# A change to a kernel

A Trainium2 kernel in raw Bass for eight cores. Each change is traced through the code before it is run; then its result is given, and at the end why.

## The reference

~~~python
import numpy as np
import jax
import jax.numpy as jnp
def _softmax(x, axis=-1):
    return jax.nn.softmax(x, axis=axis)
def _gelu(x):
    return jax.nn.gelu(x, approximate=True)
def _silu(x):
    return jax.nn.silu(x)
def _sigmoid(x):
    return jax.nn.sigmoid(x)
def _layernorm(x, axis=-1, eps=1e-05):
    m = jnp.mean(x, axis=axis, keepdims=True)
    v = jnp.var(x, axis=axis, keepdims=True)
    return (x - m) / jnp.sqrt(v + eps)
def _scatter_add(tgt, idx, src, axis=0):
    return tgt.at[idx].add(src)
def _segment_sum(src, seg, n):
    return jax.ops.segment_sum(src, seg, n)
kernel_name = 'mk_recurrent_d1_jaxref_r8_1d55e1'
def setup_inputs(seed: int=0):
    np.random.seed(seed)
    _w = jnp.asarray
    def _L0_attn_setup():
        import jax, jax.numpy as jnp
        import numpy as np
        B, L, D, H = (2, 256, 128, 16)
        Dh = D // H
        key = jax.random.key(seed)
        kx, kq, kk, kv, ko = jax.random.split(key, 5)
        scale = 1.0 / np.sqrt(D)
        return {'x': jax.random.normal(kx, (B, L, D), dtype=jnp.float32), 'Wq': jax.random.normal(kq, (D, H, Dh), dtype=jnp.float32) * scale, 'Wk': jax.random.normal(kk, (D, H, Dh), dtype=jnp.float32) * scale, 'Wv': jax.random.normal(kv, (D, H, Dh), dtype=jnp.float32) * scale, 'Wout': jax.random.normal(ko, (H, Dh, D), dtype=jnp.float32) * (1.0 / np.sqrt(D))}
    _L0_attn_in = _L0_attn_setup()
    def _L0_ffn_setup():
        import jax, jax.numpy as jnp
        import numpy as np
        DIM = 128
        HIDDEN = 384
        SCALE = 1.0 / 127.0
        def _dequant(w_int, dtype):
            return w_int.astype(dtype) * jnp.asarray(SCALE, dtype)
        key = jax.random.key(seed)
        k_x, k_g, k_u, k_d = jax.random.split(key, 4)
        x = jax.random.normal(k_x, (4, 256, DIM), dtype=jnp.float32)
        w_gate = jax.random.randint(k_g, (HIDDEN, DIM), -127, 128, dtype=jnp.int32)
        w_up = jax.random.randint(k_u, (HIDDEN, DIM), -127, 128, dtype=jnp.int32)
        w_down = jax.random.randint(k_d, (DIM, HIDDEN), -127, 128, dtype=jnp.int32)
        return {'x': x, 'w_gate': w_gate, 'w_up': w_up, 'w_down': w_down}
    _L0_ffn_in = _L0_ffn_setup()
    _d = {'L0_attn_x': _L0_attn_in['x'], 'L0_attn_Wq': _L0_attn_in['Wq'], 'L0_attn_Wk': _L0_attn_in['Wk'], 'L0_attn_Wv': _L0_attn_in['Wv'], 'L0_attn_Wout': _L0_attn_in['Wout'], 'L0_ffn_w_gate': _L0_ffn_in['w_gate'], 'L0_ffn_w_up': _L0_ffn_in['w_up'], 'L0_ffn_w_down': _L0_ffn_in['w_down']}
    _x0 = _d['L0_attn_x']
    _d['L0_attn_x'] = jax.random.normal(jax.random.fold_in(jax.random.key(seed), 1), (16, 512, 128), dtype=_x0.dtype)
    del _x0
    return _d
def reference(L0_attn_x, L0_attn_Wq, L0_attn_Wk, L0_attn_Wv, L0_attn_Wout, L0_ffn_w_gate, L0_ffn_w_up, L0_ffn_w_down):
    def _L0_attn_ref(x, Wq, Wk, Wv, Wout):
        import jax, jax.numpy as jnp
        import numpy as np
        B, L, D, H = (2, 256, 128, 16)
        Dh = D // H
        q = jnp.einsum('bld,dhe->blhe', x, Wq)
        k = jnp.einsum('bld,dhe->blhe', x, Wk)
        v = jnp.einsum('bld,dhe->blhe', x, Wv)
        a = jnp.einsum('bqhd,bkhd->bhqk', q, k) / Dh ** 0.5
        Lq = x.shape[1]
        mask = jnp.tril(jnp.ones((1, 1, Lq, Lq), dtype=jnp.bool_))
        NEG_INF = jnp.finfo(jnp.float32).min
        a = jnp.where(mask, a, NEG_INF)
        a = jax.nn.softmax(a, axis=-1)
        o = jnp.einsum('bhqk,bkhd->bqhd', a, v)
        return jnp.einsum('blhe,hed->bld', o, Wout)
    def _L0_ffn_ref(x, w_gate, w_up, w_down):
        import jax, jax.numpy as jnp
        import numpy as np
        DIM = 128
        HIDDEN = 384
        SCALE = 1.0 / 127.0
        def _dequant(w_int, dtype):
            return w_int.astype(dtype) * jnp.asarray(SCALE, dtype)
        wg = _dequant(w_gate, x.dtype)
        wu = _dequant(w_up, x.dtype)
        wd = _dequant(w_down, x.dtype)
        gate = jnp.einsum('bsd,hd->bsh', x, wg)
        up = jnp.einsum('bsd,hd->bsh', x, wu)
        h = jax.nn.silu(gate) * up
        return jnp.einsum('bsh,dh->bsd', h, wd)
    x = L0_attn_x
    xn = _layernorm(x, axis=-1)
    s = _L0_attn_ref(xn, L0_attn_Wq, L0_attn_Wk, L0_attn_Wv, L0_attn_Wout)
    g = _silu(_L0_ffn_ref(xn, L0_ffn_w_gate, L0_ffn_w_up, L0_ffn_w_down))
    x = x + s * g
    return x
_drawn_inputs = setup_inputs
def setup_inputs(seed=0):
    import zlib
    import numpy as np
    out = dict(_drawn_inputs(seed))
    spreads = {}
    factors = {}
    for name, (base, spread) in spreads.items():
        noise = np.random.default_rng([zlib.crc32(name.encode()), seed]).standard_normal(out[name].shape)
        drawn = base * np.exp(spread * noise) if base else spread * noise
        out[name] = jnp.asarray(drawn.astype(out[name].dtype))
    for name, factor in factors.items():
        out[name] = (out[name] * factor).astype(out[name].dtype)
    return out
~~~

## The kernel

This version passes the check below. Parts that the changes do not touch are left out, as marked.

~~~python
from contextlib import ExitStack
import concourse.bass as bass
from concourse import mybir
F32 = mybir.dt.float32
BF16 = mybir.dt.bfloat16
I32 = mybir.dt.int32
ACT = mybir.ActivationFunctionType
ALU = mybir.AluOpType
AXIS_X = mybir.AxisListType.X
CORES = 8
BATCHES, L, D, H = 16, 512, 128, 16
NB = BATCHES // CORES
E = D // H
HID = 384
T = L // 128
HC = HID // 128
SL = H // 2
QUARTERS = 4
N_Q = NB * QUARTERS
PAIRS = [(0, 0), (0, 1), (1, 0), (1, 1), (0, 2), (2, 0)]
MAX_ROW, MAX_STEP = 6, 32
G = 64
GROUPS = L // G
MASKED = -3.0e38
MINUS_ONES = -1.0058441162109375
# ... lines 26 to 32 stand in the diff
TILES = [([7], slice(7, 8)), ([6, 0], slice(6, 8)), ([5, 1], slice(5, 8, 2)), ([4, 2], slice(4, 8, 3)), ([3], slice(3, 4))]
# ... lines 34 to 56 stand in the diff
    count = {}
    for word in text.split():
        word, _, where = word.partition("@")
        word, _, reader = word.partition("!")
        kind = word.rstrip("0123456789.")
        if len(kind) < len(word):
            b, _, c = word[len(kind):].partition(".")
# ... lines 64 to 67 left out
        if kind == "row":
            where = "ab"[name[1] % 2]
        if reader:
            READER[name] = reader
        yield name, where or ("r" if kind in IN_RING else "")
IN_RING = ("key", "mx", "on", "oT", "out", "xT", "v", "gate", "up", "down")
ORDER = list(parse(ORDER_TEXT))
def before(kind):
    seen = [0]
    for name, _ in ORDER:
# ... lines 78 to 83 stand in the diff
    for name, where in ORDER:
        if not where:
            continue
        if where == "r":
            where, turn = f"r{turn % RING}", turn + 1
        bank_of[name] = where
        before[name] = [last[w] for w in ((where + "0", where + "1") if name[0] == "row" else (where,)) if w in last]
        for w in ((where + "0", where + "1") if name[0] == "row" else (where,)):
            last[w] = name
    return bank_of, before, last
BANK, IN_BANK_BEFORE, LAST_IN_BANK = make_banks()
def build(nc, x, wq, wk, wv, wout, wg, wu, wd, out):
    ctx = ExitStack()
    with ctx:
        def sb(name, shape, dt=F32):
            return ctx.enter_context(nc.sbuf_tensor(name, shape, dt))
        def pb(name, banks=1):
            return ctx.enter_context(nc.psum_tensor(name, [128, banks, 512], F32))
        def sem(name):
            return ctx.enter_context(nc.semaphore(name))
        wqk_sb = [sb("wq_sb", [128, D]), sb("wk_sb", [128, D])]
        wv_sb, wo_sb = sb("wv_sb", [128, D]), sb("wo_sb", [128, D])
        wg_int, wu_int = sb("wg_int", [128, HID], I32), sb("wu_int", [128, HID], I32)
        wd_int = sb("wd_int", [128, HC, D], I32)
# ... lines 108 to 113 stand in the diff
        xT = [sb(f"xT{b}", [128, L]) for b in range(NB)]
        stats = [sb(f"stats{b}", [128, T, 6]) for b in range(NB)]
        moments = [sb(f"moments{b}", [128, T, 2]) for b in range(NB)]
        var_e, rstd, newt = ([sb(f"{n}{b}", [128, T]) for b in range(NB)] for n in ("var_e", "rstd", "newt"))
        parts = [sb(f"parts{b}", [128, 2, 3, L], BF16) for b in range(NB)]
        rest = [sb(f"rest{b}", [128, 2, L]) for b in range(NB)]
        stack = [sb(f"stack{b}", [128, 2 * SL, L], BF16) for b in range(NB)]
        v_cols = [sb(f"v_cols{b}", [128, T, 2, 2, 4, 32]) for b in range(NB)]
        rowmax = sb("rowmax", [128, 2, 2, GROUPS])
        max_parts = sb("max_parts", [128, 2, 2, 2, GROUPS], BF16)
        mT_sb = sb("mT_sb", [32, 2, 128], BF16)
        probs = [sb(f"probs{n}", [128, UNITS, L]) for n in range(2)]
        o_ev = [sb(f"o_ev{n}", [128, L]) for n in range(2)]
        rden = [sb(f"rden{n}", [128, T, 8]) for n in range(2)]
        o_norm = [sb(f"o_norm{b}", [128, T, 2, 8, E]) for b in range(NB)]
        oT = [sb(f"oT{b}", [128, L]) for b in range(NB)]
        gate_s = [sb(f"gate_s{b}", [128, HC, L]) for b in range(NB)]
        hT = [sb(f"hT{b}", [128, HC, L]) for b in range(NB)]
        tanh_f = sb("tanh_f", [128, L])
        g_out = [sb(f"g_out{b}", [128, L]) for b in range(NB)]
        y_sb = [sb(f"y_sb{b}", [128, L]) for b in range(NB)]
        s1 = [pb(f"s1_{n}", 2) for n in range(2)]
        s2 = [pb(f"s2_{n}") for n in range(RING)]
        ov_bank = pb("ov")
        ov = ov_bank[:, 0, :]
        bank = {"a0": s1[0][:, 0, :], "a1": s1[0][:, 1, :], "b0": s1[1][:, 0, :], "b1": s1[1][:, 1, :],
# ... lines 140 to 145 stand in the diff
        ln_step = sem("ln_step")
        xhat = [sem(f"xhat{b}_ready") for b in range(NB)]
# ... lines 148 to 154 stand in the diff
        silu_done, up_out, h_done, tf_done = (sem(n) for n in ("silu_done", "up_out", "h_done", "tf_done"))
        g_done = [sem(f"g{b}_done") for b in range(NB)]
        rden_done, on_ready, sg_done, stored = (sem(n) for n in ("rden_done", "on_ready", "sg_done", "stored"))
        oT_out = [sem(f"oT_out{q}") for q in range(len(OUTS))]
        y_done = [sem(f"y{q}_done") for q in range(len(OUTS))]
        full = {n: sem(f"{n}_full") for n in ("xT", "qk", "v", "gate", "up", "down", "mx", "on", "oT", "out")}
        def number(name):
            kind, b, c = (*name, 0)[:3]
            return {"qk": 2 * b + c, "xT": 2 * b + c, "gate": HC * b + c, "up": HC * b + c}.get(kind, b) + 1
        def await_full(eng, name):
            eng.wait_ge(full[name[0]], number(name))
            return bank[BANK[name]]
        def read_out(name):
            if name[0] == "xT":
                return xT_out[name[2]], name[1] + 1
            if name[0] in ("mx", "oT", "down"):
                return {"mx": mT_out, "oT": oT_out, "down": g_done}[name[0]][name[1]], 1
            return {"qk": r1_done, "v": v_out, "gate": silu_done, "up": up_out,
                    "on": on_ready, "out": sg_done, "row": s1_red, "key": exp_done}[name[0]], number(name)
        def split_max(engine, waits, n):
            waits.wait_ge(s1_red, N_T * (n + 1))
            if n >= 2:
                waits.wait_ge(full["mx"], n - 1)
            engine.tensor_copy(max_parts[:, n % 2, :, 0, :], rowmax[:, n % 2]).then_inc(max_split, 1)
            waits.wait_ge(max_split, 2 * n + 1)
            engine.tensor_tensor(max_parts[:, n % 2, :, 1, :], rowmax[:, n % 2], max_parts[:, n % 2, :, 0, :],
                                 ALU.subtract).then_inc(max_split, 1)
        def copy_max(copy, waits, n):
            src = await_full(waits, ("mx", n))
            if n >= 2:
                waits.wait_ge(m_in[n % 2], 32 * (n // 2))
            copy(mT_sb[:, n % 2, :], src[0:32, 0:128]).then_inc(mT_out[n], 1)
        def copy_ov(copy, waits, name):
            half, t0, t1 = NORMS[name[1]]
            waits.wait_ge(pv_done, ATTENDS_BEFORE[name])
            if half >= 2:
                waits.wait_ge(full["on"], half - 1)
            copy(o_ev[half % 2][:, 128 * t0:128 * t1], ov[:, 128 * t0:128 * t1]).then_inc(ov_out, 1)
        def copy_oT(copy, waits, q):
            b, t0, t1 = OUTS[q]
            src = await_full(waits, ("oT", q))
            copy(oT[b][:, 128 * t0:128 * t1], src[:, 128 * t0:128 * t1]).then_inc(oT_out[q], 1)
        def split_mid(copy, waits, b, u):
            waits.wait_ge(r1_done, 2 * b + u + 1)
            copy(parts[b][:, u, 1, :], rest[b][:, u, :]).then_inc(mid_out[b][u], 1)
        def split_lo(engine, waits, b, u):
# ... lines 201 to 218 stand in the diff
            b, t0, t1 = OUTS[q]
            eng.wait_ge(y_done[q], 1)
            eng.dma_start(tokens(out, b)[:, t0:t1, :],
                          y_sb[b][:, :].rearrange("p (t d) -> p t d", t=T)[:, t0:t1, :]).then_inc(stored, 16)
        block = ctx.enter_context(nc.Block())
        @block.sync
        def _(sp):
            sp.dma_start(x_nat[0][:, 0:T // 2, :], tokens(x, 0)[:, 0:T // 2, :]).then_inc(x_in, 16)
# ... lines 227 to 242 stand in the diff
                for d in range(2):
# ... lines 244 to 258 stand in the diff
            nc.gpsimd.memset(ident[:, :], 1.0).then_inc(ident_set, 1)
            pool.wait_ge(ident_set, 1)
            nc.gpsimd.affine_select(out=ident[:, :], in_=ident[:, :], compare_op=ALU.is_equal, fill=0.0,
                                    base=0, pattern=[[1, 128]], channel_multiplier=-1).then_inc(ident_ready, 1)
            nc.gpsimd.memset(blocks_of(0, 1), MINUS_ONES).then_inc(k_set[0], 1)
            nc.gpsimd.memset(diag_f[:, :], 0.0).then_inc(ident_set, 1)
            pool.wait_ge(ident_ready, 1)
            nc.gpsimd.tensor_copy(ident_b[:, :], ident[:, :]).then_inc(identb_ready, 1)
            pool.wait_ge(ident_set, 2)
            pool.wait_ge(identb_ready, 1)
            for side in range(2):
                rows = diag_f[G * side:G * side + G, :]
                last = nc.gpsimd.affine_select(out=rows, in_=rows, compare_op=ALU.is_ge, fill=MASKED,
                                               base=0, pattern=[[-1, G]], channel_multiplier=1)
# ... lines 273 to 278 stand in the diff
                cols = v_cols[b][:, :, :, :, :, :].rearrange("p t f s c m -> p (t f) s c m")
                nc.gpsimd.memset(cols[:, :, 0, :, E:E + 1], 1.0)
                nc.gpsimd.memset(cols[:, :, 1, :, 16 + E:16 + E + 1], 1.0).then_inc(v_set[b], 1)
            def hidden(b, c):
                n = HC * b + c + 1
                pool.wait_ge(silu_done, n)
                pool.wait_ge(up_out, n)
                nc.gpsimd.tensor_tensor(hT[b][:, c, :], hT[b][:, c, :], gate_s[b][:, c, :], ALU.mult).then_inc(h_done, 1)
            def mask(n, r):
                pool.wait_ge(exp_done, UNITS * n + 2 * r + 2)
                pair = probs[n % 2][:, 2 * r:2 * r + 2, :].rearrange("p u (n c) -> p u n c", c=128)
                if r < 2:
                    blocks = [pair[:, :, 0, :]]
                elif r < 4:
                    blocks = [pair[:, 0, 0::3, :], pair[:, 1, 0::3, :]]
                else:
                    blocks = [pair[:, :, :, :].rearrange("p u n c -> p (u n) c")[:, 0::2, :]]
                for part in blocks:
# ... lines 297 to 302 stand in the diff
                if kind == "row":
                    n, t = divmod(b, N_T)
                    if t == N_T - 1 and n < N_Q - 1:
# ... lines 306 to 332 stand in the diff
                return nc.scalar.activation(dst, src, ACT.Copy)
            act.dma_start(x_nat[0][:, T // 2:T, :], tokens(x, 0)[:, T // 2:T, :]).then_inc(x_in, 16)
            act.dma_start(wg_int[:, :], wg[:, :]).then_inc(w_gu, 16)
            act.dma_start(wu_int[:, :], wu[:, :]).then_inc(w_gu, 16)
            act.dma_start(wv_sb[:, :], wv[:, :]).then_inc(w_v, 16)
            act.dma_start(wd_int[:, :, :], wd.rearrange("(c p) d -> p c d", p=128)).then_inc(w_d, 16)
# ... lines 339 to 341 left out
            def read(name):
                kind, b = name[0], name[1]
                if kind == "xT" and name[2] == 0:
                    copy(xT[b][:, 0:L // 2], await_full(act, name)[:, 0:L // 2]).then_inc(xT_out[0], 1)
                elif kind == "mx":
                    if READER.get(name) != "v":
                        copy_max(copy, act, b)
                elif kind == "ev":
                    if READER.get(name) != "v":
                        copy_ov(copy, act, name)
                elif kind == "tab":
                    nc.scalar.activation(spare[:, :], ident[:, 0:2], ACT.Exp)
                elif kind == "v":
                    src = await_full(act, name).rearrange("p (g c s e) -> p g s c e", c=4, s=2, e=E)
                    act.wait_ge(v_set[b], 2)
                    dst = v_cols[b][:, :, :, :, :, :].rearrange("p t f s c m -> p (t f) s c m")
                    copy(dst[:, :, 0, :, 0:E], src[:, :, 0])
                    copy(dst[:, :, 1, :, 16:16 + E], src[:, :, 1]).then_inc(v_out, 1)
# ... lines 360 to 365 left out
                elif kind == "down":
                    src = await_full(act, name)
                    if b and READER.get(("down", 0)) != "s":
                        act.wait_ge(g_done[0], 1)
                    nc.scalar.activation(tanh_f[:, :], src, ACT.Tanh, scale=0.5).then_inc(tf_done, 1)
                elif kind == "hi":
                    copy(parts[b][:, name[2], 0, :], await_full(act, ("qk", b, name[2]))).then_inc(hi_out, 1)
                elif kind == "mid":
                    if READER.get(name) != "p":
                        split_mid(copy, act, b, name[2])
                elif kind == "gu":
                    act.wait_ge(w_gu, 32)
                    nc.scalar.activation(wg_f[:, :], wg_int[:, :], ACT.Copy, scale=SCALE)
                    nc.scalar.activation(wu_f[:, :], wu_int[:, :], ACT.Copy, scale=SCALE).then_inc(gu_scaled, 1)
                elif kind == "wd":
                    act.wait_ge(w_d, 16)
                    nc.scalar.activation(wd_f[:, :, :], wd_int[:, :, :], ACT.Copy, scale=SCALE).then_inc(wd_scaled, 1)
                elif kind == "oT":
                    if READER.get(name) != "v":
                        copy_oT(copy, act, b)
            def exponent(n, i):
                m = UNITS * n + i
                if i == 0 and n >= 2:
                    act.wait_ge(pv_done, N_A * (n - 1))
                act.wait_ge(s2_full, m + 1)
                nc.scalar.activation(probs[n % 2][:, i, :], bank[BANK["key", m]], ACT.Exp,
                                     scale=float(E) ** -0.5).then_inc(exp_done, 1)
            for name, _ in ORDER:
                if name[0] == "key":
# ... lines 395 to 401 stand in the diff
            steps = 0
            def chained(instruction):
                nonlocal steps
                steps += 1
                instruction.then_inc(ln_step, 1)
                dve.wait_ge(ln_step, steps)
            def normalise(b):
                dve.wait_ge(x1_in if b else x_in, 16 if b else 32)
                for t in range(T):
                    last = nc.vector.bn_stats(stats[b][:, t, :], x_nat[b][:, t, :])
                chained(last)
                for t in range(T):
                    last = nc.vector.bn_aggr(moments[b][:, t, :], stats[b][:, t, :])
                chained(last)
                v, y, w = var_e[b], rstd[b], newt[b]
                chained(nc.vector.tensor_scalar(v[:, :], moments[b][:, :, 1], EPS, None, ALU.add))
                chained(nc.vector.tensor_scalar(y[:, :].bitcast(I32), v[:, :].bitcast(I32),
                                                -0.5, float(0x5F3759DF), ALU.mult, ALU.add))
                chained(nc.vector.tensor_tensor(w[:, :], y[:, :], y[:, :], ALU.mult))
                chained(nc.vector.scalar_tensor_tensor(w[:, :], w[:, :], ROOT_K, v[:, :], ALU.mult, ALU.mult))
                chained(nc.vector.scalar_tensor_tensor(w[:, :], w[:, :], ROOT_A, w[:, :], ALU.add, ALU.mult))
                chained(nc.vector.scalar_tensor_tensor(y[:, :], w[:, :], ROOT_B, y[:, :], ALU.add, ALU.mult))
                chained(nc.vector.tensor_tensor(w[:, :], y[:, :], y[:, :], ALU.mult))
                chained(nc.vector.scalar_tensor_tensor(w[:, :], w[:, :], -0.5, v[:, :], ALU.mult, ALU.mult))
                chained(nc.vector.scalar_tensor_tensor(y[:, :], w[:, :], 1.5, y[:, :], ALU.add, ALU.mult))
            def reduce_tile(n, t):
# ... lines 428 to 431 left out
                col = 0
                for group in TILES[t][0]:
                    width = G * (group + 1)
                    last = nc.vector.tensor_reduce(rowmax[:, n % 2, :, group], s1[m % 2][:, :, col:col + width],
                                                   AXIS_X, ALU.max)
                    col += width
                last.then_inc(s1_red, 1)
            def split_r1(b, u):
                src = await_full(dve, ("qk", b, u))
                dve.wait_ge(hi_out, 2 * b + u + 1)
                nc.vector.tensor_tensor(rest[b][:, u, :], src, parts[b][:, u, 0, :], ALU.subtract).then_inc(r1_done, 1)
            def read(name):
                kind = name[0]
                if kind == "xT" and name[2] == 1:
                    nc.vector.tensor_copy(xT[name[1]][:, L // 2:L], await_full(dve, name)[:, L // 2:L]).then_inc(xT_out[1], 1)
                elif kind == "mx" and READER.get(name) == "v":
                    copy_max(nc.vector.tensor_copy, dve, name[1])
                elif kind == "oT" and READER.get(name) == "v":
                    copy_oT(nc.vector.tensor_copy, dve, name[1])
                elif kind == "down" and READER.get(name) != "s":
                    src = await_full(dve, name)
                    dve.wait_ge(tf_done, 1 if READER.get(("down", 0)) == "s" else name[1] + 1)
                    nc.vector.scalar_tensor_tensor(g_out[name[1]][:, :], tanh_f[:, :], 1.0, src,
                                                   ALU.add, ALU.mult).then_inc(g_done[name[1]], 1)
                elif kind == "on":
                    p = name[1]
                    half, t0, t1 = NORMS[p]
                    b, f = divmod(half, 2)
                    src = await_full(dve, name)[:, 0:T * ON].rearrange("p (t h m) -> p t h m", t=T, m=E + 1)[:, t0:t1]
                    r = rden[half % 2][:, t0:t1, :]
                    nc.vector.reciprocal(r, src[:, :, :, E]).then_inc(rden_done, 1)
                    dve.wait_ge(rden_done, p + 1)
                    nc.vector.tensor_tensor(o_norm[b][:, t0:t1, f, :, :], src[:, :, :, 0:E],
                                            r.unsqueeze(3).broadcast_to([128, t1 - t0, 8, E]),
                                            ALU.mult).then_inc(on_ready, 1)
                elif kind == "out":
                    q = name[1]
                    b, t0, t1 = OUTS[q]
                    src = await_full(dve, name)
                    cols = slice(128 * t0, 128 * t1)
# ... lines 472 to 481 stand in the diff
                    n, t = divmod(name[1], N_T)
                    reduce_tile(n, t)
                    if t == N_T - 1 and n == N_Q - 1:
                        split_max(nc.vector, dve, n)
# ... lines 486 to 493 stand in the diff
                    split_r1(*name[1:])
                elif name[0] == "lo":
                    if READER.get(name) != "p":
                        split_lo(nc.vector, dve, *name[1:])
                elif name[0] == "ev":
                    if READER.get(name) == "v":
# ... lines 500 to 502 left out
                if name[0] == "row" or k > LAST_ROW:
# ... lines 504 to 507 left out
        def _(pe):
            mm = nc.tensor.matmul
            used_rows = ident[:, :].rearrange("p (h m) -> p h m", m=16)[:, :, 0:E + 1]
            def transposes(name, dst, tile, t0=0, t1=T, ready=None):
                for t in range(t0, t1):
                    if ready is not None:
                        pe.wait_ge(ready, t + 1)
                    last = nc.tensor.transpose(dst[:, 128 * t:128 * t + 128], tile(t), ident[:, :])
                last.then_inc(full[name[0]], 1)
# ... lines 517 to 519 left out
            def make(name):
# ... lines 521 to 523 left out
                dst = bank[BANK[name]]
                await_free(name)
                if kind == "xT":
                    pe.wait_ge(ident_ready, 1)
                    t0 = T // 2 * name[2]
                    transposes(name, dst, lambda t: x_hat[b][:, t, :], t0, t0 + T // 2, ready=xhat[b])
                elif kind == "qk":
                    u = name[2]
                    pe.wait_ge(w_qk, 32)
                    for half in range(2):
                        pe.wait_ge(xT_out[half], b + 1)
                    mm(dst, wqk_sb[u][:, :], xT[b][:, :], start=True, stop=True).then_inc(full[kind], 1)
                elif kind == "v":
                    pe.wait_ge(w_v, 16)
                    for half in range(2):
                        pe.wait_ge(xT_out[half], b + 1)
                    for t in range(T):
                        last = mm(dst[:, 128 * t:128 * t + 128], xT[b][:, 128 * t:128 * t + 128], wv_sb[:, :],
                                  start=True, stop=True)
                    last.then_inc(full[kind], 1)
                elif kind in ("gate", "up"):
                    c = name[2]
                    pe.wait_ge(gu_scaled, 1)
                    for half in range(2):
                        pe.wait_ge(xT_out[half], b + 1)
                    w = wg_f if kind == "gate" else wu_f
                    mm(dst, w[:, 128 * c:128 * c + 128], xT[b][:, :], start=True, stop=True).then_inc(full[kind], 1)
                elif kind == "down":
                    pe.wait_ge(wd_scaled, 1)
                    pe.wait_ge(h_done, HC * (b + 1))
                    for t in range(T):
                        for c in range(HC):
                            last = mm(dst[:, 128 * t:128 * t + 128], hT[b][:, c, 128 * t:128 * t + 128], wd_f[:, c, :],
                                      start=c == 0, stop=c == HC - 1)
                    last.then_inc(full[kind], 1)
                elif kind == "mx":
# ... lines 560 to 562 left out
                    mm(dst[0:32, 0:128], max_parts[:, n % 2].rearrange("p s a g -> p (s a g)"), ident_b[:, :],
                       start=True, stop=True).then_inc(full[kind], 1)
                elif kind == "on":
                    half, t0, t1 = NORMS[name[1]]
                    pe.wait_ge(ov_out, name[1] + 1)
                    for t in range(t0, t1):
                        last = mm(dst[:, ON * t:ON * t + ON], o_ev[half % 2][:, 128 * t:128 * t + 128], used_rows,
                                  start=True, stop=True)
# ... lines 571 to 577 stand in the diff
                    pe.wait_ge(w_o, 16)
                    pe.wait_ge(oT_out[name[1]], 1)
                    for t in range(t0, t1):
                        last = mm(dst[:, 128 * t:128 * t + 128], oT[b][:, 128 * t:128 * t + 128], wo_sb[:, :],
                                  start=True, stop=True)
                    last.then_inc(full[kind], 1)
            def pass1(n, t):
                b, g = divmod(n, QUARTERS)
                m = N_T * n + t
# ... lines 587 to 594 stand in the diff
                for group in groups:
                    width = G * (group + 1)
                    for side in range(2):
                        rows = slice(G * side, G * side + G)
                        for d in range(2):
                            slot = 2 * g + d
                            mm(s1[m % 2][G * d:G * d + G, side, col:col + width],
                               stack[b][rows, 2 * slot, G * group:G * group + G],
                               stack[b][rows, 2 * slot + 1, 0:width], start=col == 0, stop=False, skip_group_check=True)
                    col += width
                for side in range(2):
                    rows = slice(G * side, G * side + G)
                    for d in range(2):
                        at = s1[m % 2][G * d:G * d + G, side, :].rearrange("p (n c) -> p n c", c=G)[:, chunks, :]
                        last = mm(at, ident_b[rows, rows], diag[rows, 0:len(groups), :], start=False, stop=True,
                                  skip_group_check=True)
                last.then_inc(s1_full, 1)
            def pass2(n, i):
                r, side = divmod(i, 2)
                b, g = divmod(n, QUARTERS)
                m = UNITS * n + i
                if i == 0:
                    pe.wait_ge(m_in[n % 2], 32 * (n // 2 + 1))
                await_free(("key", m))
                dst = bank[BANK["key", m]]
                rows = slice(G * side, G * side + G)
                for d, j, col in PASS2[r]:
                    slot = 2 * g + d
# ... lines 623 to 629 stand in the diff
                b, g = divmod(n, QUARTERS)
                f, sub = divmod(g, 2)
                if i == 0 and g == 0:
                    pe.wait_ge(v_out, b + 1)
                if i == 0 and n == 0:
# ... lines 635 to 641 stand in the diff
                    col += q0 - 128 * j
                    last = mm(ov[32 * c:32 * c + 32, q0:q1], v_cols[b][:, j, f, sub, c, :],
                              probs[n % 2][:, 2 * r + side, col:col + q1 - q0],
                              start=sub == 0 and j == 0, stop=sub == 1 and j == 2, skip_group_check=True)
                last.then_inc(pv_done, 1)
            pe.wait_ge(ident_ready, 1)
            halves = ident[:, :].bitcast(BF16)
            for _ in range(WARM_UP):
                mm(ov[:, 0:256], halves[:, 0:128], halves, start=True, stop=True)
            for name, _ in ORDER:
                if name[0] == "row":
                    pass1(*divmod(name[1], N_T))
                elif name[0] == "key":
                    pass2(*divmod(name[1], UNITS))
                elif name[0] == "at":
# ... lines 657 to 659 left out
                    make(name)
_INS = ["L0_attn_x", "L0_attn_Wq", "L0_attn_Wk", "L0_attn_Wv", "L0_attn_Wout",
        "L0_ffn_w_gate", "L0_ffn_w_up", "L0_ffn_w_down"]
def kernel(**inputs):
    import concourse.bacc as _bacc
    import numpy as _np
# ... lines 666 to 672 stand in the diff
        "wout": a["L0_attn_Wout"].reshape(D, D), "wg": a["L0_ffn_w_gate"].T, "wu": a["L0_ffn_w_up"].T,
        "wd": a["L0_ffn_w_down"].T,
    }
    shared = {f"in_{name}": _np.ascontiguousarray(w) for name, w in laid.items()}
    x = a["L0_attn_x"]
    maps = [{"in_x": _np.ascontiguousarray(x[c * NB:(c + 1) * NB]), **shared} for c in range(CORES)]
# ... lines 679 to 681 left out
    args.append(nc.dram_tensor("y", (NB, L, D), _mybir.dt.float32, kind="ExternalOutput").ap())
# ... lines 683 to 685 left out
~~~

## The check

Each version is built for the chip and then run in the instruction-level simulator with its race detector on. The run must end, and the outputs must be finite and agree with the reference within bounds. A version can fail by a data race, a semaphore race, a deadlock, NaN or inf, wrong values, a read of memory that it has not written, or a refusal by the build. The simulator fills memory that was never written with NaN and refuses most reads of bytes that still belong to an earlier tile. The race detector takes semaphore waits and drains, with what follows from them, as order. Queue order serves between TensorE's matmuls and transposes, except in the row-tile case below; on another engine it does not order a compute instruction's write after an earlier compute instruction's read, whatever the distance. It also counts as data races, when nothing orders them, two engines on one PSUM bank and 32-partition quadrant, reads included; two matmuls from different row tiles of one tiling mode into one bank and quadrant; and two Pool instructions in which different Q7 cores both read or both write the same 16 partitions, the cores being counted from each operand's start partition. A wait on an engine's compute instruction covers its earlier compute instructions. Most reads of SBUF or PSUM bytes last written under another tensor's name are refused, padding included.

## Change 1, to the kernel above

~~~diff
--- before.py
+++ after.py
@@ -26,7 +26,6 @@
 SCALE = 1.0 / 127.0
 EPS = 1e-5
 ROOT_K, ROOT_A, ROOT_B = 0.6127942105392479, -2.0433118260677015, 1.8766131094701306
-LN_STEPS = 11
 ON = SL * (E + 1)
 WARM_UP = 46
 RING = 3
@@ -34,23 +33,14 @@
 N_T = len(TILES)
 PASS2 = [[(0, 0, 0)], [(1, 0, 0)], [(0, 1, 0), (0, 3, 384)], [(1, 1, 0), (1, 3, 384)], [(0, 2, 0), (1, 2, 256)]]
 UNITS = 2 * len(PASS2)
-MASKS = 7
-MASKS_FOR = (2, 6, 7, 6)
+HELD_BY = {0: (0, 1), 1: (2, 3), 3: (2, 3), 2: (4,)}
 ATTENDS = [(0, 0, L), (1, 128, L), (3, 384, L), (2, 256, L)]
 N_A = len(ATTENDS)
-NORMS = [(half, 0, T) for half in range(2 * NB - 1)] + [(2 * NB - 1, 0, T // 2), (2 * NB - 1, T // 2, T)]
-OUTS = [(b, 0, T) for b in range(NB - 1)] + [(NB - 1, 0, T // 2), (NB - 1, T // 2, T)]
+LAST_PIECES = [(0, 2), (2, 4)]
+NORMS = [(half, 0, T) for half in range(2 * NB - 1)] + [(2 * NB - 1, t0, t1) for t0, t1 in LAST_PIECES]
+OUTS = [(b, 0, T) for b in range(NB - 1)] + [(NB - 1, t0, t1) for t0, t1 in LAST_PIECES]
 ORDER_TEXT = """
-zero0 norm0 gu xT0.0@o xT0.1@b1 gate0.0@a0 v0@a1 hat0!p norm1 gate0.1@o vset0 hat1 q0@b1 hi0.0 res0.0 k0@a0
-hi0.1 mid0.0 up0.0 res0.1 xT1.0@o xT1.1@a1 mid0.1 gate0.2 hi1.0 q1@b1 vset1 k1@o up0.1 lo0.0 wd up0.2 up1.0
-hi1.1 lo0.1 gate1.0 res1.0 zero1 v1 res1.1 row row up1.1 gate1.1 row mid1.0 row mid1.1 gate1.2 lo1.0!p row up1.2
-row row mx down0!s row tab lo1.1!p row down1@o row key key row key row mx key key key key row key at key row key
-row key key at row key key key row at at mx key key row key at row key key at row key key key row at row mx key
-key row key at ev key key row on key row at key row row key key at mx row key key at at key key key row row key
-key key row key key at mx key row key key row key at key key key row at at row ev key key key at key key row on
-row mx key row at at row key key oT at key key key row out@a0 key key key at key key mx!v at key key at at ev
-key key key at key key on@b1 key key at key key at key key at key key at at at at on@b1 on@a0 ev ev oT!v oT!v@b0
-out@b1 out
+gu xT0.0@a1 late norm0 hat0 xT0.1@b0 hi0.0 q0@b0 up0.0@b1 norm1 hat1 vset0 zero0 zero1 vset1 k0@a0 gate0.0 res0.0 gate0.1 xT1.0@a1 hi0.1 mid0.0 mid0.1 hi1.0 xT1.1 res0.1 gate0.2 up0.1 q1@a1 hi1.1 lo0.0 lo0.1 k1@a0 res1.0 res1.1 up0.2 gate1.0@a1 v0@b1 up1.0 v1 wo mid1.0 row wd row gate1.1 row up1.1@o row up1.2 row gate1.2 tab lo1.0 row lo1.1 mid1.1 row down0 mx row row down1@o row key row key!m key row mx key!m key key row key key key row at key key key row at key row key key at at key mx row key row key at row key key at key key row key row at row key key at key ev row mx row key key on row key key at row key key row mx at key key row key at key row key key row at key key key at key row key key row key at key mx row key at at ev row key key on row key row key at key key row at mx key key at row key row key key oT key key row at out!p key key at mx key key key at at key key at ev key key key at key key!m at key key!m at on key key!m key key!m at key key!m at at ev at at on@b0 ev on@a0 oT@a1 oT@b1 out@a0 out@b0
 """
 READER = {}
 def parse(text):
@@ -78,6 +68,12 @@
         seen.append(seen[-1] + (name[0] == kind))
     return {name: n for (name, _), n in zip(ORDER, seen)}
 ATTENDS_BEFORE, OV_READ_BEFORE = before("at"), before("ev")
+HATS_BEFORE = before("hat")
+def masked_by_pe(n, r):
+    return READER.get(("key", UNITS * n + 2 * r + 1)) == "m"
+def masks_until(n, r):
+    return sum(len(set(j for _, j, _ in PASS2[k])) for q in range(n + 1) for k in range(len(PASS2) if q < n else r + 1)
+               if not masked_by_pe(q, k))
 LAST_ROW = max(k for k, (name, _) in enumerate(ORDER) if name[0] == "row")
 def make_banks():
     bank_of, before, last, turn = {}, {}, {}, 0
@@ -108,6 +104,7 @@
         wg_f, wu_f, wd_f = sb("wg_f", [128, HID]), sb("wu_f", [128, HID]), sb("wd_f", [128, HC, D])
         ident, ident_b = sb("ident", [128, 128]), sb("ident_b", [128, 128], BF16)
         diag_f, diag = sb("diag_f", [128, G]), sb("diag", [128, 2, G], BF16)
+        late_f, late = sb("late_f", [128, 2 * G]), sb("late", [128, 2 * G], BF16)
         spare = sb("spare", [128, 2])
         x_nat = [sb(f"x_nat{b}", [128, T, D]) for b in range(NB)]
         x_hat = [sb(f"x_hat{b}", [128, T, D]) for b in range(NB)]
@@ -140,6 +137,7 @@
                 "o": ov, **{f"r{n}": s2[n][:, 0, :] for n in range(RING)}}
         x_in, x1_in, w_qk, w_gu, w_v, w_d, w_o = (sem(n) for n in ("x_in", "x1_in", "w_qk", "w_gu", "w_v", "w_d", "w_o"))
         ident_set, ident_ready, identb_ready, diag_ready = (sem(n) for n in ("ident_set", "ident_ready", "identb_ready", "diag_ready"))
+        late_ready = sem("late_ready")
         q_set, k_set = [sem(f"q_set{b}") for b in range(NB)], [sem(f"k_set{b}") for b in range(NB)]
         gu_scaled, wd_scaled = sem("gu_scaled"), sem("wd_scaled")
         v_set, v_out = [sem(f"v_set{b}") for b in range(NB)], sem("v_out")
@@ -148,7 +146,7 @@
         xT_out = [sem(f"xT_out{half}") for half in range(2)]
         hi_out, r1_done = sem("hi_out"), sem("r1_done")
         mid_out, lo_done = ([[sem(f"{n}{b}_{u}") for u in range(2)] for b in range(NB)] for n in ("mid_out", "lo_done"))
-        stack_in = [[sem(f"stack_in{b}_{half}") for half in range(2)] for b in range(NB)]
+        stack_in = [[sem(f"stack_in{b}_{g}") for g in range(QUARTERS)] for b in range(NB)]
         s1_full, s1_red = sem("s1_full"), sem("s1_red")
         max_split, mT_out, m_in = sem("max_split"), [sem(f"mT_out{n}") for n in range(N_Q)], [sem(f"m_in{n}") for n in range(2)]
         s2_full, exp_done, masked, pv_done, ov_out = (sem(n) for n in ("s2_full", "exp_done", "masked", "pv_done", "ov_out"))
@@ -201,18 +199,24 @@
             waits.wait_ge(mid_out[b][u], 1)
             engine.tensor_tensor(parts[b][:, u, 2, :], rest[b][:, u, :], parts[b][:, u, 1, :],
                                  ALU.subtract).then_inc(lo_done[b][u], 1)
-        def scale(engine, b):
+        def scale(b):
             for t in range(T):
-                engine.tensor_scalar(x_hat[b][:, t, :], x_nat[b][:, t, :], moments[b][:, t, 0:1], rstd[b][:, t:t + 1],
-                                     ALU.subtract, ALU.mult).then_inc(xhat[b], 1)
+                nc.vector.tensor_scalar(x_hat[b][:, t, :], x_nat[b][:, t, :], moments[b][:, t, 0:1], rstd[b][:, t:t + 1],
+                                        ALU.subtract, ALU.mult).then_inc(xhat[b], 1)
+        def add_x(engine, waits, q):
+            b, t0, t1 = OUTS[q]
+            cols = slice(128 * t0, 128 * t1)
+            waits.wait_ge(sg_done, q + 1)
+            engine.tensor_tensor(y_sb[b][:, cols], y_sb[b][:, cols], x_nat[b][:, t0:t1, :].rearrange("p t d -> p (t d)"),
+                                 ALU.add).then_inc(y_done[q], 1)
         def tokens(t, b):
             return t[b].rearrange("(t p) d -> p t d", p=128)
         pitch, parts_pitch = 2 * SL * L, 6 * L
-        def spread(eng, b, half, pair):
+        def spread(eng, b, g, pair):
             i, j = PAIRS[pair]
-            src = bass.AP(parts[b], 64 * half * parts_pitch + i * L, [[parts_pitch, 64], [(3 + j - i) * L, 2], [1, L]])
-            dst = bass.AP(stack[b], pair * pitch + SL * half * L, [[8 * pitch, 16], [L, SL], [1, L]])
-            eng.dma_start(dst, src).then_inc(stack_in[b][half], 16)
+            src = bass.AP(parts[b], 32 * g * parts_pitch + i * L, [[parts_pitch, 32], [(3 + j - i) * L, 2], [1, L]])
+            dst = bass.AP(stack[b], pair * pitch + 4 * g * L, [[8 * pitch, 16], [L, 4], [1, L]])
+            eng.dma_start(dst, src).then_inc(stack_in[b][g], 16)
         def blocks_of(b, u):
             return stack[b][:, u::2, :].bitcast(F32)
         def store(eng, q):
@@ -227,16 +231,16 @@
             sp.dma_start(wqk_sb[0][:, :], wq[:, :]).then_inc(w_qk, 16)
             sp.dma_start(wqk_sb[1][:, :], wk[:, :]).then_inc(w_qk, 16)
             sp.dma_start(x_nat[1][:, :, :], tokens(x, 1)).then_inc(x1_in, 16)
-            def spread_half(b, half):
+            def spread_quarter(b, g):
                 sp.wait_ge(q_set[b], 1)
                 sp.wait_ge(k_set[b], 1)
                 sp.wait_ge(hi_out, 2 * b + 2)
-                spread(sp, b, half, 0)
+                spread(sp, b, g, 0)
                 for ready, pairs in ((mid_out[b], (1, 2, 3)), (lo_done[b], (4, 5))):
                     for u in range(2):
                         sp.wait_ge(ready[u], 1)
                     for pair in pairs:
-                        spread(sp, b, half, pair)
+                        spread(sp, b, g, pair)
             def send_max(n):
                 b, g = divmod(n, QUARTERS)
                 sp.wait_ge(mT_out[n], 1)
@@ -244,15 +248,16 @@
                     dst = bass.AP(stack[b], MAX_ROW * pitch + 2 * (2 * g + d) * L, [[MAX_STEP * pitch, 4], [G, GROUPS], [1, G]])
                     src = bass.AP(mT_sb, (n % 2) * 128 + d * G, [[256, 4 * GROUPS], [1, G]])
                     sp.dma_start(dst, src).then_inc(m_in[n % 2], 16)
-            spread_half(0, 0)
-            spread_half(0, 1)
+            for g in range(QUARTERS):
+                spread_quarter(0, g)
             for n in range(N_Q):
                 send_max(n)
-                if n < 2:
-                    spread_half(1, n)
+                if n < QUARTERS:
+                    spread_quarter(1, n)
                 if n == 6:
                     store(sp, 0)
-            store(sp, 1)
+            for q in range(1, len(OUTS) - 1):
+                store(sp, q)
             sp.wait_ge(stored, 16 * len(OUTS))
         @block.gpsimd
         def _(pool):
@@ -273,6 +278,16 @@
             last.then_inc(diag_ready, 1)
             pool.wait_ge(diag_ready, 1)
             nc.gpsimd.tensor_copy(diag[:, :, :], diag_f[:, :].unsqueeze(1).broadcast_to([128, 2, G])).then_inc(diag_ready, 1)
+            def late_queries():
+                nc.gpsimd.memset(late_f[:, :], 0.0).then_inc(late_ready, 1)
+                pool.wait_ge(late_ready, 1)
+                for side in range(2):
+                    rows = late_f[G * side:G * side + G, :]
+                    last = nc.gpsimd.affine_select(out=rows, in_=rows, compare_op=ALU.is_ge, fill=MASKED,
+                                                   base=-G, pattern=[[1, 2 * G]], channel_multiplier=-1)
+                last.then_inc(late_ready, 1)
+                pool.wait_ge(late_ready, 2)
+                nc.gpsimd.tensor_copy(late[:, :], late_f[:, :]).then_inc(late_ready, 1)
             def v_constants(b):
                 nc.gpsimd.memset(v_cols[b][:, :, :, :, :, :].rearrange("p t f s c m -> p (t f s c m)"), 0.0).then_inc(v_set[b], 1)
                 pool.wait_ge(v_set[b], 1)
@@ -297,6 +312,9 @@
                     nc.gpsimd.affine_select(out=part, in_=part, compare_op=ALU.is_ge, fill=0.0, base=0,
                                             pattern=[[0, part.shape[1]], [1, 128]],
                                             channel_multiplier=-1).then_inc(masked, 1)
+            def out_of_the_way(name):
+                if HATS_BEFORE[name]:
+                    pool.wait_ge(xhat[HATS_BEFORE[name] - 1], T)
             seen = set()
             for name, _ in ORDER:
                 kind, b = name[0], name[1]
@@ -306,27 +324,27 @@
                         split_max(nc.gpsimd, pool, n)
                 elif kind == "key" and b % 2:
                     n, i = divmod(b, UNITS)
-                    mask(n, i // 2)
+                    if not masked_by_pe(n, i // 2):
+                        mask(n, i // 2)
                 elif kind in ("gate", "up"):
                     if name[1:] in seen:
                         hidden(*name[1:])
                     seen.add(name[1:])
+                elif kind == "late":
+                    late_queries()
                 elif kind == "zero":
+                    out_of_the_way(name)
                     nc.gpsimd.memset(blocks_of(1, b), MINUS_ONES if b else 0.0).then_inc((k_set if b else q_set)[1], 1)
                 elif kind == "vset":
+                    out_of_the_way(name)
                     v_constants(b)
                 elif READER.get(name) == "p":
-                    if kind == "hat":
-                        pool.wait_ge(ln_step, LN_STEPS * (b + 1))
-                        scale(nc.gpsimd, b)
-                    elif kind == "mid":
+                    if kind == "mid":
                         split_mid(nc.gpsimd.tensor_copy, pool, b, name[2])
                     elif kind == "lo":
                         split_lo(nc.gpsimd, pool, b, name[2])
-                elif name == ("out", 0):
-                    pool.wait_ge(sg_done, 1)
-                    nc.gpsimd.tensor_tensor(y_sb[0][:, :], y_sb[0][:, :], x_nat[0][:, :, :].rearrange("p t d -> p (t d)"),
-                                            ALU.add).then_inc(y_done[0], 1)
+                    elif kind == "out":
+                        add_x(nc.gpsimd, pool, b)
         @block.scalar
         def _(act):
             def copy(dst, src):
@@ -395,7 +413,7 @@
                     exponent(*divmod(name[1], UNITS))
                 else:
                     read(name)
-            store(act, 2)
+            store(act, len(OUTS) - 1)
         @block.vector
         def _(dve):
             nc.vector.memset(blocks_of(0, 0), 0.0).then_inc(q_set[0], 1)
@@ -472,10 +490,8 @@
                     dve.wait_ge(g_done[b], 1)
                     nc.vector.scalar_tensor_tensor(y_sb[b][:, cols], g_out[b][:, cols], 1.0 if READER.get(("down", b)) == "s" else 0.5,
                                                    src[:, cols], ALU.mult, ALU.mult).then_inc(sg_done, 1)
-                    if q:
-                        dve.wait_ge(sg_done, q + 1)
-                        nc.vector.tensor_tensor(y_sb[b][:, cols], y_sb[b][:, cols],
-                                                x_nat[b][:, t0:t1, :].rearrange("p t d -> p (t d)"), ALU.add).then_inc(y_done[q], 1)
+                    if READER.get(name) != "p":
+                        add_x(nc.vector, dve, q)
             made = []
             for k, (name, _) in enumerate(ORDER):
                 if name[0] == "row":
@@ -486,8 +502,7 @@
                 elif name[0] == "norm":
                     normalise(name[1])
                 elif name[0] == "hat":
-                    if READER.get(name) != "p":
-                        scale(nc.vector, name[1])
+                    scale(name[1])
                 elif name[0] == "xT":
                     read(name)
                 elif name[0] == "res":
@@ -571,7 +586,7 @@
                     last.then_inc(full[kind], 1)
                 elif kind == "oT":
                     b, t0, t1 = OUTS[name[1]]
-                    pe.wait_ge(on_ready, 2 * b + 1 + t1 // (t1 - t0) if b == NB - 1 else 2 * b + 2)
+                    pe.wait_ge(on_ready, max(p for p, (half, n0, n1) in enumerate(NORMS) if half // 2 == b and n0 < t1) + 1)
                     transposes(name, dst, lambda t: o_norm[b][:, t].rearrange("p f h e -> p (f h e)"), t0, t1)
                 elif kind == "out":
                     b, t0, t1 = OUTS[name[1]]
@@ -587,8 +602,8 @@
                 if m == 0:
                     pe.wait_ge(identb_ready, 1)
                     pe.wait_ge(diag_ready, 2)
-                if g % 2 == 0 and t == 0:
-                    pe.wait_ge(stack_in[b][g // 2], 16 * len(PAIRS))
+                if t == 0:
+                    pe.wait_ge(stack_in[b][g], 16 * len(PAIRS))
                 await_free(("row", m))
                 groups, chunks = TILES[t]
                 col = 0
@@ -623,7 +638,14 @@
                     for h in range(2):
                         last = mm(dst[G * h:G * h + G, col:col + L - 128 * j],
                                   stack[b][rows, 2 * slot + 1, 128 * j + G * h:128 * j + G * h + G],
-                                  stack[b][rows, 2 * slot, 128 * j:L], start=True, stop=True)
+                                  stack[b][rows, 2 * slot, 128 * j:L], start=True, stop=not masked_by_pe(n, r),
+                                  skip_group_check=True)
+                if masked_by_pe(n, r):
+                    pe.wait_ge(late_ready, 3)
+                    for d, j, col in PASS2[r]:
+                        for h in range(2):
+                            last = mm(dst[G * h:G * h + G, col:col + G * h + G], ident_b[rows, rows], late[rows, G - G * h:2 * G],
+                                      start=False, stop=True, skip_group_check=True)
                 last.then_inc(s2_full, 1)
             def attend(n, i):
                 j, q0, q1 = ATTENDS[i]
@@ -635,7 +657,11 @@
                     pe.wait_ge(*read_out(LAST_IN_BANK["o"]))
                 if OV_READ_BEFORE["at", N_A * n + i]:
                     pe.wait_ge(ov_out, OV_READ_BEFORE["at", N_A * n + i])
-                pe.wait_ge(masked, MASKS * n + MASKS_FOR[j])
+                for r in HELD_BY[j]:
+                    if masked_by_pe(n, r):
+                        pe.wait_ge(exp_done, UNITS * n + 2 * r + 2)
+                    else:
+                        pe.wait_ge(masked, masks_until(n, r))
                 for c in range(4):
                     d, side = divmod(c, 2)
                     r, col = {0: (d, 0), 1: (2 + d, 0), 2: (4, 256 * d), 3: (2 + d, 384)}[j]
@@ -666,7 +692,7 @@
     from concourse import mybir as _mybir
     from concourse.bass_utils import run_bass_kernel_spmd as _run
     def by_slot(w):
-        return w.reshape(D, 2, 2, 2, 2, E).transpose(0, 1, 3, 5, 4, 2).reshape(D, D)
+        return w.reshape(D, 2, 2, 2, 2, E).transpose(0, 1, 4, 3, 5, 2).reshape(D, D)
     a = {name: _np.asarray(inputs[name]) for name in _INS}
     laid = {
         "wq": by_slot(a["L0_attn_Wq"]), "wk": by_slot(a["L0_attn_Wk"]), "wv": a["L0_attn_Wv"].reshape(D, D),
~~~

### Trace

1. Hunks, in order.
- LN_STEPS, MASKS and MASKS_FOR go. HELD_BY and LAST_PIECES come. NORMS and OUTS are written from LAST_PIECES. ORDER_TEXT is replaced.
- `HATS_BEFORE`, `masked_by_pe` and `masks_until` are new.
- New SBUF tensors `late_f` [128,128] F32 and `late` BF16, and a new semaphore `late_ready`.
- `stack_in` becomes one semaphore per quarter; `spread` moves 32 partitions instead of 64.
- `scale` runs on Vector only. `add_x` is factored out and may run on Pool.
- SP issues `spread_quarter` four times per batch; store loops are rewritten.
- Pool gains `late_queries` and `out_of_the_way`, and skips masks that PE applies.
- PE: `oT` wait rewritten, `stack_in` wait per quarter, `pass2` gains late matmuls, and `attend` waits per row pair.
- `by_slot` transposes differently.

2. NORMS and OUTS. LAST_PIECES [(0,2),(2,4)] with NB=2, T=4 gives NORMS of 3+2 entries and OUTS of 1+2, the same lists as before. The `oT` wait: q=0 (b=0) takes the largest p with half//2==0, p=1, so 2. q=1 (t1=2): p=2 (half 2) and p=3 (n0=0), so 4. q=2: p=4, so 5. The old formula gave 2, 4 and 5. Equal.

3. Spread and `by_slot`. The source is 32 partitions × 2 × 512; the destination is 16 × 4 × 512: equal counts. Source partition 32g+2a+x lands at stack partition 8a+pair, slot columns 4g+2x+{0,1}, so slot 2g+x. The weight order must therefore be (g, a, d), a being side then e. The new transpose gives axes 1,4 (g = 2f+sub), then 3 (side), 5 (e), 2 (d). The old order gave slot 4·axis1+2·axis4+axis2, the same heads per slot. Each quarter's count is 6·16 = 96 against `16 * len(PAIRS)`. Does `pass1` wait per quarter? `if t == 0` does so for each n. Closed.

4. SP order: can it block? `spread_quarter(1, n)` follows `send_max(n)`. It needs `lo_done[1]`; lo1.0 and lo1.1 stand before the first `mx` in ORDER. Rows of n=4 need stack_in[1][0], sent just after send_max(0). No cycle appears here.

5. Pool waits. `zero0` follows hat0 and hat1, so HATS_BEFORE is 2 and Pool waits for xhat[1] ≥ 4. Vector's `normalise(1)` waits only for x1_in and its own steps, and the Vector reads standing between (xT0.1) need PE, ident_ready and ACT; ident is set by Pool before its ORDER loop. No wait there points back at zero0. The `wo` token's handling, if any, is in omitted lines.

6. `late`: who writes it, and in what layout? The memset of `late_f` increments to 1, then the two affine_selects take partitions 0–63 and 64–127, the second incrementing to 2, then the copy into `late` to 3. Condition: c' − 64 − p ≥ 0 keeps 0, else −3e38. For h=0, `late[rows, 64:128]`, c'=64+c, keeps c ≥ p. For h=1, `late[rows, 0:128]`, keeps c ≥ 64+p. Widths 64 and 128 match `col:col+G*h+G`. PE waits `late_ready` 3 before the read. The mask values and bytes are right.

7. The mask counts. A masked pair contributes 1,1,2,2,1 for r=0..4, as the number of `blocks` parts does (1 for r<2, 2 for r<4, 1 for r=4). `masks_until` sums those not given to PE. HELD_BY: j=0 needs r 0,1; j=1 and 3 need 2,3; j=2 needs 4; this agrees with PASS2. Where PE masks, `attend` waits for exp_done at UNITS·n+2r+2. Closed.

8. Which pairs go to PE? From the front: "row key row key!m key row mx key!m" gives keys 0, 1!m, 2, 3!m, so n=0, r=0 and r=1. From the back, with 80 keys (8 quarters × 10): the last pair is 78, 79!m; before it 76, 77!m; 74, 75!m; 72, 73!m; and 70, 71!m. So quarter 7 has all five pairs r=0..4 masked by PE.

9. Does the added matmul accumulate? In `pass2` every score matmul has `start=True`. Per the Trainium skill's PSUM page, a first_mm matmul clears the written-bits over the whole 2 KiB bank in each 32-partition quadrant it writes, not only over its own columns; a later matmul without it overwrites where the bit is clear.
 - r=0 (one entry, (0,0,0)): h=0 writes partitions 0–63, columns 0:512; h=1 writes 64–127. Different quadrants, so bits stay set. The late matmul with `start=False` adds. Right for keys 1 and 3.
 - r=2: `PASS2[2]` is (0,1,0),(0,3,384). First j=1, h=0: partitions 0–63, columns 0:384, bits set. h=1: partitions 64–127, the same. Then j=3, col=384, h=0, `start=True`: clears the bits of the whole bank in quadrants 0 and 1, and sets only columns 384:512. h=1 does so for quadrants 2 and 3. Data in 0:384 remains, bits clear.
 - Then the late matmul for (j=1, col=0), h=0: `dst[0:64, 0:64]`, `start=False`, bits clear: it overwrites. Scores in columns 0:64 become 0 or −3e38. h=1 overwrites `dst[64:128, 0:128]`. For j=3, bits are set and the add is right.
 - r=3 does the same; r=4, (0,2,0),(1,2,256), loses the columns of d=0.

10. Does anything restore the scores? The next reader is `exponent`, `ACT.Exp` on the whole bank, after s2_full. Kept entries of the block then give exp(0)=1 instead of exp of the score less the row maximum. All are finite. `skip_group_check=True` on these matmuls removes a group check by name; the chip raises no error on this either, as that page says. `pass1` avoids the same trap with `start=col == 0`.

11. Size of the effect. In batch 1 of each core, quarter 7, the diagonal blocks j=1 (both d) and j=2 (d=0) get weight 1 for each kept key. The weight should be at most 1, generally well under, so these softmaxes flatten over up to 128 keys. The queries hit span 128–383. s is then multiplied by g, which is large because the dequantised FFN weights lie in [−1,1]. The output error should be far beyond rounding.

12. Other places. Late matmuls use the same row half as the scores in that bank (`rows` of one side), so there is no row-tile conflict in PE. ACT reads only after s2_full, which the last late matmul increments. `add_x` for out 0 on Pool has SBUF operands only and waits sg_done 1. Stores: SP takes 0 and 1, ACT takes 2, and `stored` waits 48.

13. Weighing. The ordering and counts traced so far close. The fault in step 9 occurs on every schedule, needs no timing, and gives finite numbers. The forecast is wrong values, with some room for an unseen race in the reordered ORDER.

Verdict before the run: it gives wrong values (chance of passing: 6 in 100).

### Result

The version gave wrong values.

~~~text
output 0 (16, 512, 128): relative error 1.454e-01 (under 2e-2 is asked for); farthest at (11, 137, 107): 385.9373779296875 for 698.78173828125
~~~

## Trying a fix

Step 9 found this fault. Index 11 is batch 1 on its core, and query 137 lies in the j=1 block that quarter 7's r=2 and r=3 overwrite: 385.937 for 698.782. Only the first score entry per bank may clear the bits, so `start=col == 0` is needed.

~~~diff
--- before.py
+++ after.py
@@ -639,5 +639,5 @@
                         last = mm(dst[G * h:G * h + G, col:col + L - 128 * j],
                                   stack[b][rows, 2 * slot + 1, 128 * j + G * h:128 * j + G * h + G],
-                                  stack[b][rows, 2 * slot, 128 * j:L], start=True, stop=not masked_by_pe(n, r),
+                                  stack[b][rows, 2 * slot, 128 * j:L], start=col == 0, stop=not masked_by_pe(n, r),
                                   skip_group_check=True)
                 if masked_by_pe(n, r):
~~~

Both h matmuls of the first entry clear their own two quadrants. The second entry has disjoint columns, finds clear bits there and overwrites, so every score survives and the late matmuls add. Pairs that Pool masks gain the same flags harmlessly. No wait, count or byte of space changes, and the failing run reported no race. The remaining risk is a second numeric fault hidden under the large error. Chance of passing: 94 in 100.

The patched version passed the check.

The run confirms that the patch cures the fault: the late matmuls now add to every score entry, in the simulator; the patched version was not run on a chip. It adds no wait and gives up no part of the change. `start=col == 0` also changes the flags of pairs that Pool masks, whose second entries write columns that the first left clear. No second place needs mending: `pass1` and `attend` already limit their starts.

## Why change 1 failed

What decides the case is the PSUM page of the Trainium skill: a first matmul clears the written-bits, not the data, of the whole bank in the quadrants it writes, and a later one overwrites where the bit is clear. Before the change nothing accumulated onto these scores, since Pool masked `probs` after the exponent. A chip would be harmed, since the page gives this as measured trn2 behaviour with no error raised; not run there.

The trace in hindsight. The forecast was right. Step 9 decided it, with step 8 showing that quarter 7 reaches r=2, 3 and 4. The counts in steps 2, 6 and 12 hold when recounted.

Step 5 left the `wo` token to omitted lines, and step 13 left room for an unseen race in the new order. The patched version passes with both unchanged, so the check settles them for the simulator. Step 11's size of the error was an estimate, and the result bears it out. Its extent was too wide: for h=0 the late matmul writes only the first 64 columns of the block, so keys 0–63 keep their scores for queries 64–127. Each query of a hit block gets weight 1 for at most 64 keys, not 128. The trace named no second fault, and the passing run shows none.

To carry over. When a change adds an accumulating matmul to a PSUM bank that several `start=True` matmuls fill at disjoint columns, follow the written-bits per bank and quadrant: only the columns written by the last start or after it still add. Check each entry list separately, as those with a single entry come out right.
